# A change to a kernel

A Trainium2 kernel in raw Bass. Each change is traced through the code before it is run; then its result is given, and at the end why.

## The inputs

From the reference program:

~~~python
kernel_name = 'mk_early_fusion_d1_tok_img512_r4_22b54b'
~~~

The reference program's inputs, by name, type and shape:

~~~text
x: float32 [8, 3, 112, 112]
txt: float32 [8, 128, 128]
L0_tok_W_patch: float32 [768, 128]
L0_tok_b_patch: float32 [128]
L0_tok_pos_embed: float32 [1, 49, 128]
L0_tok_W_coord: float32 [128, 8]
L0_tok_b_coord: float32 [8]
L0_tok_W_spinor: float32 [128, 4]
L0_tok_b_spinor: float32 [4]
L0_tok_W_embed: float32 [8, 128]
L0_tok_b_embed: float32 [128]
L0_tok_ln_gamma: float32 [128]
L0_tok_ln_beta: float32 [128]
L0_tok_W_out: float32 [128, 128]
L0_tok_b_out: float32 [128]
L0_attn_W_qkv: float32 [128, 384]
L0_attn_b_qkv: float32 [384]
L0_attn_W_out: float32 [128, 128]
L0_attn_b_out: float32 [128]
L0_attn_decay_logits: float32 [8]
L0_attn_ln_g: float32 [128]
L0_attn_ln_b: float32 [128]
L0_ffn_attn_w: float32 [128, 1]
L0_ffn_attn_b: float32 [1]
L0_ffn_gate_w: float32 [128, 8]
L0_ffn_gate_b: float32 [8]
L0_ffn_w1: float32 [8, 128, 512]
L0_ffn_b1: float32 [8, 512]
L0_ffn_w2: float32 [8, 512, 128]
L0_ffn_b2: float32 [8, 128]
~~~

## The kernel

This version passes the check below. Parts that the changes do not touch are left out, as marked.

~~~python
from contextlib import ExitStack
import numpy as np
import concourse.bass as bass
from concourse import mybir
F32 = mybir.dt.float32
BF16 = mybir.dt.bfloat16
I32 = mybir.dt.int32
U32 = mybir.dt.uint32
ALU = mybir.AluOpType
ACT = mybir.ActivationFunctionType
AX_X = mybir.AxisListType.X
BATCH, CHANNELS, IMAGE, PATCH = 8, 3, 112, 16
GRID = IMAGE // PATCH
PATCHES = GRID * GRID
PATCH_DIM = CHANNELS * PATCH * PATCH
PATCH_CHUNKS = PATCH_DIM // 128
TEXT = 128
D = 128
COORDS, SPINOR = 8, 4
SPINOR_AT = 32
SEQ = PATCHES + TEXT
COLS = BATCH * SEQ
TOK_COLS = BATCH * PATCHES
TOK_HALF = TOK_COLS // 2
SPLIT = PATCH_CHUNKS // 2
HEADS = 8
HEAD = D // HEADS
EXPERTS, HIDDEN, TOP = 8, 512, 2
HID_CHUNKS = HIDDEN // 128
EPS = 1e-5
PER = 2
GROUPS = BATCH // PER
GC = PER * SEQ
BANK = 512
TILE = PER * PATCHES
TEXT_COLS = PER * TEXT
LO = 128
HI = SEQ - LO
PAIR_COLS = 2 * SEQ + 2 * HI
UNITS = BATCH * TOP
WARM_UPS = 8
LATE_GROUPS = (1, 2, 3)
MATS = [("center", D), ("coord_spinor", SPINOR_AT + SPINOR), ("embed", D), ("pos", PATCHES), ("head_mask", HEADS),
        ("tok_out", D), ("qkv", 3 * D), ("attn_out", D), ("gate", EXPERTS), ("bias_v", D), ("bias_gate", EXPERTS),
        ("block_ones", D), ("causal", LO), ("diag", BATCH * TOP), ("ones_mean", D), ("spinor_sum", D),
        ("causal_hi", HI), ("position", SEQ)]
VECS = ["b_patch", "b_coord_spinor", "b_embed", "tok_gamma", "tok_beta", "b_tok_out", "b_q", "b_k", "b_attn_out",
        "decay", "attn_gamma", "attn_beta", "pool_w", "pool_b"]
EARLY = 5
AT = {}
for _name, _n in MATS[:EARLY] + [(_v, 1) for _v in VECS] + MATS[EARLY:]:
    AT[_name] = (sum(n for _, n in AT.values()), _n)
PARAM_COLS = sum(n for _, n in AT.values())
EARLY_COLS = AT["tok_out"][0]
MID_COLS = AT["attn_out"][0]
LOADED_COLS = AT["ones_mean"][0]
CHAINS = ((0,), (1,), (2, 3))
CODES = SPINOR_AT + SPINOR
MS = D + SPINOR
W1_AT, W2_AT, B1_AT, B2_AT = 0, HIDDEN, 2 * HIDDEN, 2 * HIDDEN + HID_CHUNKS
EXPERT_COLS = B2_AT + 1
def build(nc, patches, text, w_patch, params, experts, out):
    ctx = ExitStack()
    with ctx:
        def sb(name, shape, dt=F32):
            return ctx.enter_context(nc.sbuf_tensor(name, shape, dt))
        def sem(name):
            return ctx.enter_context(nc.semaphore(name))
        prm = sb("prm", [128, LOADED_COLS])
        patch_in = sb("patch_in", [128, 2, PATCH_CHUNKS, TOK_HALF])
        patch_w = sb("patch_w", [128, PATCH_CHUNKS, D])
        expert_w = sb("expert_w", [128, EXPERTS, EXPERT_COLS])
        x_tok = sb("x_tok", [128, 2, TOK_HALF])
        ident = sb("ident", [128, 128])
        mean_tab = sb("mean_tab", [128, 128])
        code_rows = sb("code_rows", [CODES, 128])
        w_codes = sb("w_codes", [128, MS])
# ... lines 78 to 157 left out
        ps = ctx.enter_context(nc.psum_tensor("ps", [128, 8 * BANK], F32))
        def P(name):
            at, n = AT[name]
            return prm[:, at:at + n]
        def bank(k, n=GC, rows=slice(0, 128), at=0):
            return ps[rows, k * BANK + at:k * BANK + at + n]
        def gcols(t, g):
            return t[:, g * GC:(g + 1) * GC]
        def bcols(t, b):
            return t[:, b * SEQ:(b + 1) * SEQ]
        def rcols(t, b):
            return t[:, bass.ds(b * SEQ, SEQ)]
        VALUE, AV, POST_X, POST_Y = range(4, 8)
        ROW = 32
        PAIRS = HEADS // 2
        HIGH_AT = 2 * SEQ
        def row_group(j):
            return slice(ROW * j, ROW * j + ROW)
        def score_banks(n):
            two = ps[:, 2 * n * BANK:(2 * n + 2) * BANK].rearrange("p (k c) -> p k c", k=2)
            return two[:, :, 0:PAIR_COLS]
        HID_BANKS = ((0, 1), (2, 3), (AV, POST_X))
        OUT_BANKS = (VALUE, POST_Y)
        GATE_AT = PER * SEQ
        SPREAD_AT = GATE_AT + EXPERTS
        GATE_BANKS = (VALUE, 3, VALUE, VALUE)
        SPREAD_BANKS = (3, POST_Y, AV, AV)
        GATES_AT = (GATE_AT, GATE_AT, GATE_AT, SPREAD_AT)
        SPREADS_AT = (SPREAD_AT, SPREAD_AT, SPREAD_AT, SPREAD_AT + 2 * PER * TOP)
        def post_x(g):
            return (POST_X, POST_Y, POST_X, VALUE)[g]
        def out_var_bank(g):
            return 0 if g in (1, 2) else post_y(g)
        def post_y(g):
            return (POST_Y, POST_X, POST_Y, AV)[g]
        CHAIN_BANKS = ((0, 1), (2, 3), (VALUE, AV))
        SETUP_BANK = AV
        TEXT_BANKS = (POST_X, POST_Y, POST_X, POST_Y)
        QK_BANKS = ((0, 1), (POST_X, POST_Y), (POST_X, POST_Y), (POST_X, POST_Y))
        def by_batch(t, g):
            return t[:, g * GC:(g + 1) * GC].rearrange("p (b l) -> p b l", b=PER)
        def pairs_of_half(t, a):
            return t[:, a * BATCH // 2 * TEXT:(a + 1) * BATCH // 2 * TEXT].rearrange("p (b l) -> p b l", l=TEXT)
        def text_of(t, g):
            return by_batch(t, g)[:, :, PATCHES:SEQ]
        def dense(t, g):
            return t[:, g * TEXT_COLS:(g + 1) * TEXT_COLS]
        def pairs_of(flat):
            return flat.rearrange("p (b l) -> p b l", b=PER)
        def images_of(t, k):
            first, n = CHAINS[k][0], len(CHAINS[k]) * PER
            return t[:, :].rearrange("p (b l) -> p b l", b=BATCH)[:, PER * first:PER * first + n, 0:PATCHES]
        def tiles_of(t, k):
            return t[:, CHAINS[k][0]:CHAINS[k][-1] + 1, :]
        def tiles_before(k):
            return CHAINS[k][0]
        def tiles_through(k):
            return CHAINS[k][-1] + 1
        def chain_of(g):
            return g if g < 2 else 2
        def x_tile(t):
            return x_tok[:, t // 2, (t % 2) * TILE:(t % 2 + 1) * TILE]
        def rows_place(k, which, i, n=D, width=D, at=0):
            return bank(CHAIN_BANKS[k][which], n, slice(0, TILE), at=i * width + at)
        def cols_place(k, which, i):
            return bank(CHAIN_BANKS[k][which], TILE, at=i * TILE)
        def cols_of_chain(k, which):
            return bank(CHAIN_BANKS[k][which], len(CHAINS[k]) * TILE)
        def text_bank(g, at=0):
            return bank(TEXT_BANKS[g], TEXT_COLS, at=at)
        def group_decay(t):
            return t[:, :].unsqueeze(1).to_broadcast([128, PER, SEQ])
        def hid_set(u):
            return u if u < 2 else (u - 2) % 3
        def last_in_set(u):
            return u - 2 if u < 4 else u - 3
        def hid_place(u, c):
            return bank(HID_BANKS[hid_set(u)][c // 2], SEQ, at=(c % 2) * SEQ)
        def out_place(u):
            if u < 2:
                return bank(POST_Y, SEQ, at=u * SEQ)
            return bank(OUT_BANKS[u % 2], SEQ)
        patch_w_loaded = [sem(f"patch_w_loaded{n}") for n in range(2)]
# ... lines 241 to 276 left out
        tokens_turned = sem("tokens_turned")
        xn_image_ready = sem("xn_image_ready")
        image_beta_ready = sem("image_beta_ready")
        masks_ready = sem("masks_ready")
        pair_mask_ready = sem("pair_mask_ready")
# ... lines 282 to 302 left out
        text_rstd_ready = sem("text_rstd_ready")
        text_normed = sem("text_normed")
        q_done = [sem(f"q_done{n}") for n in range(4)]
        q_parts_ready = [sem(f"q_parts_ready{n}") for n in range(4)]
# ... lines 307 to 377 left out
        def _(pool):
# ... lines 379 to 395 left out
            def decay_keys(g):
                pool.wait_ge(decay_ready, 2)
                pool.wait_ge(k_elu_ready[g], 1)
                nc.gpsimd.tensor_tensor(by_batch(k_dec, g), by_batch(k_seq, g), group_decay(decay_k),
                                        ALU.mult).then_inc(k_dec_ready[g], 1)
            def multiply_sums(g):
                pool.wait_ge(q_elu_ready[g], 1)
                pool.wait_ge(k_sum_ready, PER * (g + 1))
                nc.gpsimd.tensor_tensor(gcols(qk_sum, g), gcols(q_seq, g), gcols(k_sum, g),
                                        ALU.mult).then_inc(qk_sum_ready, 1)
            def add_beta(g):
                pool.wait_ge(text_loaded[g // 2], 16)
                nc.gpsimd.tensor_scalar(text_of(h_beta, g), pairs_of(dense(h_text, g)), P("attn_beta"), None,
                                        ALU.add).then_inc(h_beta_ready, 1)
# ... lines 410 to 439 left out
            def late_exponent(g):
                pool.wait_ge(gates_shifted, g - LATE_GROUPS[0] + 1)
                nc.gpsimd.tensor_tensor(gl[:, g, 2, :], euler[:], gl[:, g, 4, :], ALU.pow).then_inc(gate_exp_ready, 1)
            def fetch(u):
                if u >= 8:
                    pool.wait_ge(eo_ready, u - 7)
                elif u >= 4:
                    pool.wait_ge(copy_scores_done, BATCH)
                e = pool.value_load(expert_of[0:1, u:u + 1], min_val=0, max_val=EXPERTS - 1)
                nc.gpsimd.tensor_copy(w_fix[u % 8], expert_w[:, bass.ds(e, 1), :].rearrange("p a n -> p (a n)"))\
                    .then_inc(w_fixed, 1)
# ... lines 451 to 466 left out
        def _(act):
# ... lines 468 to 486 left out
            def token_weights():
                act.wait_ge(tok_weights_done, 1)
                nc.scalar.activation(w_tokens[:], bank(SETUP_BANK, D), ACT.Identity).then_inc(tok_weights_ready, 1)
                nc.scalar.activation(b_tokens[:], bank(SETUP_BANK, D, slice(0, TILE), at=D), ACT.Identity)\
                    .then_inc(tok_weights_ready, 1)
            def square_text(g):
                act.wait_ge(text_centered, g + 1)
                nc.scalar.activation(dense(sq1, g), text_bank(g), ACT.Square).then_inc(text_squared, 1)
            def rstd_text(g):
                act.wait_ge(text_var_done, g + 1)
                nc.scalar.activation(dense(sq1, g), text_bank(g, TEXT_COLS), ACT.Ln, bias=eps_col[:, 0:1])\
                    .then_inc(text_log, 1)
                act.wait_ge(text_log, g + 1)
                nc.scalar.activation(dense(rstd1, g), dense(sq1, g), ACT.Exp, scale=-0.5)\
                    .then_inc(text_rstd_ready, 1)
            def spinor_square(k):
                act.wait_ge(codes_done, k + 1)
                for i, t in enumerate(CHAINS[k]):
                    nc.scalar.activation(spinor_sq[:, t, :], rows_place(k, 1, i, SPINOR, MS, at=D), ACT.Square,
                                         accum_out=k0[:, t:t + 1]).then_inc(k0_ready, 1)
            def keep_enh_cols(k):
                act.wait_ge(enh_turned, k + 1)
                nc.scalar.activation(tiles_of(enh_cols, k).rearrange("p n c -> p (n c)"), cols_of_chain(k, 0),
                                     ACT.Identity).then_inc(enh_cols_ready, 1)
            def enh_rstd(k):
                two = slice(tiles_before(k), tiles_through(k))
                act.wait_ge(enh_stats_ready, tiles_through(k))
                nc.scalar.activation(tok_rstd[:, 0, 0, two], tok_stats[:, 0, two, 1], ACT.Ln, bias=eps_col[0:TILE, 0:1])\
                    .then_inc(enh_log, 1)
                act.wait_ge(enh_log, k + 1)
                nc.scalar.activation(tok_rstd[:, 0, 1, two], tok_rstd[:, 0, 0, two], ACT.Exp, scale=-0.5)\
                    .then_inc(enh_rstd_ready, 1)
            def h_rstd(k):
                two = slice(tiles_before(k), tiles_through(k))
                act.wait_ge(h_stats_ready, tiles_through(k))
                nc.scalar.activation(tok_rstd[:, 1, 0, two], tok_stats[:, 1, two, 1], ACT.Ln, bias=eps_col[0:TILE, 0:1])\
                    .then_inc(h_log, 1)
                act.wait_ge(h_log, k + 1)
                nc.scalar.activation(tok_rstd[:, 1, 1, two], tok_rstd[:, 1, 0, two], ACT.Exp, scale=-0.5)\
                    .then_inc(h_rstd_ready, 1)
            def image_beta(k):
                act.wait_ge(h_turned, k + 1)
                nc.scalar.activation(images_of(h_beta, k), cols_of_chain(k, 1).rearrange("p (b l) -> p b l", l=PATCHES),
                                     ACT.Identity, bias=P("attn_beta")).then_inc(image_beta_ready, 1)
            def q_parts(g):
                act.wait_ge(q_done[g], 1)
                nc.scalar.activation(gcols(q_exp, g), bank(QK_BANKS[g][0]), ACT.Exp, bias=P("b_q"))\
                    .then_inc(q_parts_ready[g], 1)
                nc.scalar.activation(gcols(q_seq, g), bank(QK_BANKS[g][0]), ACT.Relu, bias=P("b_q"))\
                    .then_inc(q_parts_ready[g], 1)
            def k_parts(g):
                act.wait_ge(k_done[g], 1)
                nc.scalar.activation(gcols(k_exp, g), bank(QK_BANKS[g][1]), ACT.Exp, bias=P("b_k"))\
                    .then_inc(k_parts_ready[g], 1)
                nc.scalar.activation(gcols(k_seq, g), bank(QK_BANKS[g][1]), ACT.Relu, bias=P("b_k"))\
                    .then_inc(k_parts_ready[g], 1)
            decays()
            token_weights()
            square_text(0)
            spinor_square(0)
            spinor_square(1)
            square_text(1)
            keep_enh_cols(0)
            enh_rstd(0)
            keep_enh_cols(1)
            enh_rstd(1)
            rstd_text(0)
            h_rstd(0)
            h_rstd(1)
            rstd_text(1)
            image_beta(0)
            image_beta(1)
            q_parts(0)
            spinor_square(2)
            k_parts(0)
            keep_enh_cols(2)
            enh_rstd(2)
            q_parts(1)
            h_rstd(2)
            k_parts(1)
            def copy_late(b):
                act.wait_ge(copy_scores_done, b + 1)
                nc.scalar.activation(s_all[b % 2][:, 2:4, :], score_banks(1), ACT.Identity).then_inc(copied, 1)
            def den_reciprocal(g):
                act.wait_ge(den_done, g + 1)
                nc.scalar.activation(den_log[g % 2][:], bank(VALUE), ACT.Ln, bias=eps_col[:, 1:2],
                                     scale=float(HEAD) ** -0.5)\
                    .then_inc(den_log_ready, 1)
                act.wait_ge(den_log_ready, g + 1)
                nc.scalar.activation(gcols(rden, g), den_log[g % 2][:], ACT.Exp, scale=-1.0)\
                    .then_inc(rden_ready, 1)
            def square_out(g):
                act.wait_ge(out_done, g + 1)
                nc.scalar.activation(sq2[:, g % 2, :], bank(post_x(g)), ACT.Square, bias=out_stat[:, 3:4])\
                    .then_inc(out_squared, 1)
            def rstd_out(g):
                act.wait_ge(out_var_done, g + 1)
                nc.scalar.activation(sq2[:, g % 2, :], bank(out_var_bank(g)), ACT.Ln, bias=eps_col[:, 0:1])\
                    .then_inc(out_log, 1)
                act.wait_ge(out_log, g + 1)
                nc.scalar.activation(rstd2[:, g % 2, :], sq2[:, g % 2, :], ACT.Exp, scale=-0.5)\
                    .then_inc(out_rstd_ready, 1)
            def square_h1(g):
                act.wait_ge(h1_centered, g + 1)
                nc.scalar.activation(sq2[:, g % 2, :], bank(post_y(g)), ACT.Square).then_inc(h1_squared, 1)
            def rstd_h1(g):
                act.wait_ge(h1_var_done, g + 1)
                nc.scalar.activation(sq2[:, g % 2, :], bank(post_x(g)), ACT.Ln, bias=eps_col[:, 0:1])\
                    .then_inc(h1_log, 1)
                act.wait_ge(h1_log, g + 1)
                nc.scalar.activation(rstd2[:, g % 2, :], sq2[:, g % 2, :], ACT.Exp, scale=-0.5)\
                    .then_inc(h1_rstd_ready, 1)
            def exp_pool(g):
                act.wait_ge(score_bias_ready, g + 1)
                for b in (PER * g, PER * g + 1):
                    nc.scalar.activation(bcols(pool_exp, b), bank(post_x(g), SEQ, at=(b % PER) * SEQ), ACT.Exp,
                                         bias=score_bias[:, b:b + 1], accum_out=exp_sum[:, b:b + 1])\
                        .then_inc(pool_exp_ready, 1)
            def gelu_hidden(u):
                if u >= 3:
                    act.wait_ge(down_done, u - 2)
                for c in range(HID_CHUNKS):
                    if c % 2 == 0:
                        act.wait_ge(up_done, u * 2 + (c // 2 + 1))
                    nc.scalar.activation(hid[u % 3][:, c, :], hid_place(u, c), ACT.Gelu,
                                         bias=w_fix[u % 8][:, B1_AT + c:B1_AT + c + 1]).then_inc(hid_ready, 1)
            def exp_gate(g):
                act.wait_ge(gate_shift_ready, g + 1)
                nc.scalar.activation(gl[:, g, 2, :], gl[:, g, 0, :], ACT.Exp, bias=gl[:, g, 1, 0:1],
                                     accum_out=gl[:, g, 1, 1:2]).then_inc(gate_exp_ready, 1)
            image_beta(2)
            copy_late(0)
            square_text(2)
            square_text(3)
            rstd_text(2)
            copy_late(1)
            rstd_text(3)
            den_reciprocal(0)
            q_parts(2)
            k_parts(2)
            copy_late(2)
            den_reciprocal(1)
            q_parts(3)
            k_parts(3)
            copy_late(3)
            square_out(0)
            rstd_out(0)
            copy_late(4)
            den_reciprocal(2)
            square_h1(0)
            rstd_h1(0)
# ... lines 638 to 664 left out
            def gelu_out(u):
                act.wait_ge(down_done, max(u + 1, 2))
                if u >= 2:
                    act.wait_ge(acc_ready, u - 1)
                nc.scalar.activation(eo[u % 2], out_place(u), ACT.Gelu,
                                     bias=w_fix[u % 8][:, B2_AT:B2_AT + 1]).then_inc(eo_ready, 1)
# ... lines 671 to 676 left out
        def _(dve):
# ... lines 678 to 697 left out
            def code_weights():
                dve.wait_ge(code_rows_done, 1)
                dve.tensor_copy(code_rows[:], bank(SETUP_BANK, 128, slice(0, CODES))).then_inc(code_rows_ready, 1)
                dve.tensor_tensor(manifold_col[:], P("b_embed"), bank(SETUP_BANK, 1, at=D), ALU.add)\
                    .then_inc(code_rows_ready, 1)
                dve.wait_ge(code_rows_ready, 2)
                dve.tensor_scalar(manifold_bias[:], ones[:, 0:TILE], manifold_col[:], None, ALU.mult)\
                    .then_inc(manifold_bias_ready, 1)
            def keep_code_weights():
                dve.wait_ge(w_codes_done, 1)
                dve.tensor_copy(w_codes[:, 0:D], bank(SETUP_BANK, D)).then_inc(w_codes_ready, 1)
            def token_gamma():
                dve.wait_ge(mid_params_loaded, 16)
                dve.tensor_scalar(w_gamma[:], P("tok_out"), P("tok_gamma"), None, ALU.mult).then_inc(w_gamma_ready, 1)
            def projection_weights():
                dve.wait_ge(params_loaded, 16)
                dve.reduce_sum(out_stat[:, 0:1], P("attn_out"), axis=AX_X).then_inc(w_out_step, 1)
                dve.tensor_scalar(pool_w128[:], ones[:, 0:128], P("pool_w"), None, ALU.mult).then_inc(w_out_step, 1)
                dve.wait_ge(w_out_step, 2)
                dve.tensor_scalar(out_stat[:, 1:2], out_stat[:, 0:1], 1.0 / D, None, ALU.mult)\
                    .then_inc(w_out_step, 1)
                dve.wait_ge(w_out_step, 3)
                dve.tensor_scalar(w_out_c[:], P("attn_out"), out_stat[:, 1:2], None, ALU.subtract)\
                    .then_inc(w_out_step, 1)
            def decay_tables():
                dve.wait_ge(decay_ready, 2)
                dve.wait_ge(pair_mask_ready, 1)
                for r in range(2):
                    dve.tensor_scalar(decay_pair[:, r, :], decay_q[:], pair_mask[:, r:r + 1], float(HEAD) ** -0.5,
                                      ALU.mult, ALU.mult).then_inc(pair_decay_ready, 1)
            def projection_bias():
                dve.wait_ge(v_done, 1)
                dve.tensor_tensor(out_stat[:, 3:4], P("b_attn_out"), bank(VALUE, 1, at=2 * D), ALU.subtract)\
                    .then_inc(w_out_step, 1)
            def add_positions(t):
                a, i = t // 2, t % 2
                dve.wait_ge(embed_done, a + 1)
                dve.scalar_tensor_tensor(out=pairs_of(x_tile(t)), in0=pairs_of(bank(VALUE, TILE, at=i * TILE)),
                                         scalar=P("b_patch"),
                                         in1=P("pos").unsqueeze(1).to_broadcast([128, PER, PATCHES]),
                                         op0=ALU.add, op1=ALU.add).then_inc(x_ready, 1)
            def keep_x_rows(k):
                n = len(CHAINS[k])
                dve.wait_ge(x_split, k + 1)
                dve.tensor_copy(tiles_of(x_rows, k).rearrange("p n c -> p (n c)"),
                                bank(CHAIN_BANKS[k][0], n * D, slice(0, TILE))).then_inc(x_kept, 1)
            def enhance(k):
                dve.wait_ge(x_kept, k + 1)
                for i, t in enumerate(CHAINS[k]):
                    dve.wait_ge(k0_ready, tiles_through(k))
                    dve.scalar_tensor_tensor(out=enh_rows[:, t, :], in0=rows_place(k, 1, i, D, MS), scalar=k0[:, t:t + 1],
                                             in1=x_rows[:, t, :], op0=ALU.mult, op1=ALU.add).then_inc(enh_ready, 1)
            def enh_stats(k):
                for t in CHAINS[k]:
                    dve.wait_ge(enh_ready, t + 1)
                    dve.bn_stats(tok_sums[:, 0, t, :], enh_rows[:, t, :]).then_inc(enh_summed, 1)
                for t in CHAINS[k]:
                    dve.wait_ge(enh_summed, t + 1)
                    dve.bn_aggr(tok_stats[:, 0, t, :], tok_sums[:, 0, t, :]).then_inc(enh_stats_ready, 1)
            def tokens(k):
                if k == 0:
                    dve.wait_ge(tok_weights_ready, 2)
                dve.wait_ge(enh_rstd_ready, k + 1)
                dve.wait_ge(tokens_done, k + 1)
                for i, t in enumerate(CHAINS[k]):
                    dve.scalar_tensor_tensor(out=h_rows[:, t, :], in0=rows_place(k, 1, i), scalar=tok_rstd[:, 0, 1, t:t + 1],
                                             in1=b_tokens[:], op0=ALU.mult, op1=ALU.add).then_inc(h_rows_ready, 1)
            def h_stats(k):
                for t in CHAINS[k]:
                    dve.wait_ge(h_rows_ready, t + 1)
                    dve.bn_stats(tok_sums[:, 1, t, :], h_rows[:, t, :]).then_inc(h_summed, 1)
                for t in CHAINS[k]:
                    dve.wait_ge(h_summed, t + 1)
                    dve.bn_aggr(tok_stats[:, 1, t, :], tok_sums[:, 1, t, :]).then_inc(h_stats_ready, 1)
            def normalize_tokens(k):
                dve.wait_ge(h_rstd_ready, k + 1)
                for t in CHAINS[k]:
                    dve.tensor_scalar(x_rows[:, t, :], h_rows[:, t, :], tok_stats[:, 1, t, 0:1], tok_rstd[:, 1, 1, t:t + 1],
                                      ALU.subtract, ALU.mult).then_inc(tokens_normed, 1)
            def keep_image(k):
                dve.wait_ge(tokens_turned, k + 1)
                dve.tensor_copy(images_of(xn, k), cols_of_chain(k, 0).rearrange("p (b l) -> p b l", l=PATCHES))\
                    .then_inc(xn_image_ready, 1)
            def normalize_text(g):
                dve.wait_ge(text_rstd_ready, g + 1)
                dve.tensor_tensor(text_of(xn, g), pairs_of(text_bank(g)), pairs_of(dense(rstd1, g)),
                                  ALU.mult).then_inc(text_normed, 1)
            def elu_q(g):
                dve.wait_ge(q_parts_ready[g], 2)
                dve.scalar_tensor_tensor(out=gcols(q_seq, g), in0=gcols(q_exp, g), scalar=1.0, in1=gcols(q_seq, g),
                                         op0=ALU.min, op1=ALU.add).then_inc(q_elu_ready[g], 1)
            def pair_queries(g):
                shape = [128, 2, PER, SEQ]
                dve.wait_ge(pair_decay_ready, 2)
                dve.wait_ge(q_elu_ready[g], 1)
                dve.tensor_tensor(q_pair[:, :, g * GC:(g + 1) * GC].rearrange("p r (b l) -> p r b l", b=PER),
                                  by_batch(q_seq, g).unsqueeze(1).to_broadcast(shape),
                                  decay_pair[:].unsqueeze(2).to_broadcast(shape), ALU.mult).then_inc(q_pair_ready[g], 1)
            def elu_k(g):
                dve.wait_ge(k_parts_ready[g], 2)
                dve.scalar_tensor_tensor(out=gcols(k_seq, g), in0=gcols(k_exp, g), scalar=1.0, in1=gcols(k_seq, g),
                                         op0=ALU.min, op1=ALU.add).then_inc(k_elu_ready[g], 1)
            def decay_keys(g):
                dve.wait_ge(k_elu_ready[g], 1)
                dve.tensor_tensor(by_batch(k_dec, g), by_batch(k_seq, g), group_decay(decay_k),
                                  ALU.mult).then_inc(k_dec_ready[g], 1)
            def running_sums(b):
                dve.wait_ge(k_elu_ready[b // PER], 1)
                dve.tensor_tensor_scan(bcols(k_sum, b), lam[:, 3:4].to_broadcast([128, SEQ]), bcols(k_seq, b), 0.0,
                                       ALU.mult, ALU.add).then_inc(k_sum_ready, 1)
            code_weights()
            token_gamma()
            keep_code_weights()
            decay_tables()
            add_positions(0)
            add_positions(1)
            keep_x_rows(0)
            enhance(0)
            keep_x_rows(1)
            enhance(1)
            enh_stats(0)
            enh_stats(1)
            tokens(0)
            h_stats(0)
            tokens(1)
            h_stats(1)
            normalize_text(0)
            normalize_tokens(0)
            keep_image(0)
            normalize_tokens(1)
            keep_image(1)
            add_positions(2)
            add_positions(3)
            normalize_text(1)
            keep_x_rows(2)
            enhance(2)
            enh_stats(2)
            elu_q(0)
            pair_queries(0)
            elu_k(0)
            decay_keys(0)
            tokens(2)
            h_stats(2)
            elu_q(1)
            normalize_tokens(2)
            keep_image(2)
            elu_k(1)
            pair_queries(1)
            projection_weights()
            def add_value_bias(b):
                dve.wait_ge(v_done, b + 1)
                if b >= 2:
                    dve.wait_ge(av_done, b - 1)
                if b == 0:
                    dve.wait_ge(bias_v_ready, 1)
                halves = v_all[b % 2][:].rearrange("p (j r) (a c) -> p j (r a) c", r=2, a=2)[:, :, 0:4:3, :]
                dve.tensor_tensor(halves, bank(VALUE, 2 * D).rearrange("p (j r c) -> p j r c", r=2, c=HEAD),
                                  bias_v2[:].rearrange("p (j r c) -> p j r c", r=2, c=HEAD),
                                  ALU.add).then_inc(v_ready, 1)
            def mask(b):
                dve.wait_ge(mask_scores_done, b + 1)
                if b == 0:
                    dve.wait_ge(masks_ready, 3)
                dve.tensor_tensor(s_all[b % 2][:, 0:2, :], score_banks(0),
                                  mask_all[:].unsqueeze(1).to_broadcast([128, 2, PAIR_COLS]),
                                  ALU.mult).then_inc(masked, 1)
            def divide(b):
                dve.wait_ge(rden_ready, b // PER + 1)
                dve.wait_ge(av_done, b + 1)
                dve.tensor_tensor(bcols(att, b), bank(AV, SEQ), bcols(rden, b), ALU.mult).then_inc(att_ready, 1)
            def residual(g):
                dve.wait_ge(out_rstd_ready, g + 1)
# ... lines 870 to 873 left out
                dve.wait_ge(h_beta_ready, g + 1)
                dve.wait_ge(image_beta_ready, chain_of(g) + 1)
                dve.wait_ge(out_mul, g + 1)
                dve.scalar_tensor_tensor(out=gcols(h1, g), in0=attn_x[:, g % 2, :], scalar=P("attn_gamma"),
                                         in1=gcols(h_beta, g), op0=ALU.mult, op1=ALU.add).then_inc(h1_ready, 1)
            def normalize_h1(g):
                dve.wait_ge(h1_rstd_ready, g + 1)
                dve.tensor_tensor(gcols(xn3, g), bank(post_y(g)), rstd2[:, g % 2, :], ALU.mult).then_inc(h1_normed, 1)
# ... lines 882 to 900 left out
            def gate_logits(g):
                dve.wait_ge(gate_done, g + 1 if g < 2 else GROUPS)
                dve.tensor_tensor(gl[:, g, 0, :], bank(GATE_BANKS[g], EXPERTS, slice(0, PER), at=GATES_AT[g]),
                                  P("bias_gate")[0:PER, :], ALU.add).then_inc(gate_logits_ready, 1)
                dve.wait_ge(gate_logits_ready, g + 1)
                dve.tensor_reduce(gl[:, g, 1, 0:1], gl[:, g, 0, :], axis=AX_X, op=ALU.max, negate=True)\
                    .then_inc(gate_shift_ready, 1)
# ... lines 908 to 941 left out
            def shift_gates(g):
                dve.wait_ge(gate_shift_ready, g + 1)
                dve.tensor_scalar(gl[:, g, 4, :], gl[:, g, 0, :], gl[:, g, 1, 0:1], None, ALU.add)\
                    .then_inc(gates_shifted, 1)
            def sum_gates(g):
                dve.wait_ge(gate_exp_ready, g + 1)
                dve.reduce_sum(gl[:, g, 1, 1:2], gl[:, g, 2, :], axis=AX_X).then_inc(gates_summed, 1)
            def keep_gates(g):
                n = PER * TOP
                dve.wait_ge(gate_bcast_done, g + 1 if g < 2 else GROUPS)
                src, at = SPREAD_BANKS[g], SPREADS_AT[g]
                dve.tensor_copy(gate_all[:, g * n:(g + 1) * n], bank(src, n, at=at)).then_inc(gates_ready, 1)
                dve.tensor_copy(expert_of[:, g * n:(g + 1) * n], bank(src, n, slice(0, 1), at=at + n))\
                    .then_inc(gates_ready, 1)
# ... lines 956 to 1010 left out
            def combine(b):
                u = 2 * b
                dve.wait_ge(eo_ready, u + 1)
                dve.scalar_tensor_tensor(out=acc, in0=eo[0], scalar=gate_all[:, u:u + 1], in1=bcols(h1, b),
                                         op0=ALU.mult, op1=ALU.add).then_inc(acc_ready, 1)
            def combine_last(b):
                u = 2 * b + 1
                dve.wait_ge(acc_ready, u)
                dve.wait_ge(eo_ready, u + 1)
                dve.scalar_tensor_tensor(out=bcols(out_sb, b), in0=eo[1], scalar=gate_all[:, u:u + 1], in1=acc,
                                         op0=ALU.mult, op1=ALU.add).then_inc(acc_ready, 1)
                dve.wait_ge(acc_ready, u + 1)
# ... lines 1023 to 1051 left out
        def _(pe):
            def mm(*args, **kw):
                return nc.tensor.matmul(*args, **kw)
# ... lines 1055 to 1057 left out
            def keep_warm(products, at):
                for _ in range(products):
                    mm(bank(at, SEQ), ones[:, 0:128], ones[:], start=True, stop=True)
            def embed(a, first, end):
                if a == 1 and first == 0:
                    pe.wait_ge(x_ready, 2)
                for c in range(first, end):
                    if c % SPLIT == 0:
                        pe.wait_ge(patches_loaded[a][c // SPLIT], 16)
                        pe.wait_ge(patch_w_loaded[c // SPLIT], 16)
                    last = mm(bank(VALUE, TOK_HALF), patch_w[:, c, :], patch_in[:, a, c, :], start=(c == 0),
                              stop=(c == PATCH_CHUNKS - 1))
                if end == PATCH_CHUNKS:
                    last.then_inc(embed_done, 1)
            def turn_codes():
                pe.wait_ge(ident_ready, 2)
                mm(bank(SETUP_BANK, 128, slice(0, CODES)), P("coord_spinor"), ident[:], start=True, stop=True)
                mm(bank(SETUP_BANK, 1, at=D), P("embed")[0:CODES, :], P("b_coord_spinor")[0:CODES, :], start=True,
                   stop=True).then_inc(code_rows_done, 1)
            def fuse_codes():
                pe.wait_ge(code_rows_ready, 2)
                mm(bank(SETUP_BANK, D), code_rows[:], P("embed")[0:CODES, :], start=True, stop=True)\
                    .then_inc(w_codes_done, 1)
            def fuse_tokens():
                pe.wait_ge(w_gamma_ready, 1)
                pe.wait_ge(bias_rows_ready, 2)
                pe.wait_ge(w_codes_ready, 1)
                mm(bank(SETUP_BANK, D), center, w_gamma[:], start=True, stop=True)
                mm(bank(SETUP_BANK, D, slice(0, TILE), at=D), beta_rows[:], P("tok_out"), start=True, stop=False)
                mm(bank(SETUP_BANK, D, slice(0, TILE), at=D), out_bias_rows[:], ident[:], start=False, stop=True)\
                    .then_inc(tok_weights_done, 1)
            def code_biases(k):
                if k == 0:
                    pe.wait_ge(manifold_bias_ready, 1)
                    pe.wait_ge(code_bias_ready, 1)
                elif k == 2:
                    pe.wait_ge(tok_weights_ready, 2)
                for i in range(len(CHAINS[k])):
                    mm(rows_place(k, 1, i, D, MS), manifold_bias[:], ident[:], start=(i == 0), stop=False)
                    mm(rows_place(k, 1, i, SPINOR, MS, at=D), code_bias[:], ident[0:CODES, SPINOR_AT:CODES], start=False,
                       stop=False)
            def split_tokens(k):
                pe.wait_ge(x_ready, tiles_through(k))
                for i, t in enumerate(CHAINS[k]):
                    rows = mm(rows_place(k, 0, i), x_tile(t), ident[:], start=True, stop=True)
                rows.then_inc(x_split, 1)
                if k == 0:
                    pe.wait_ge(w_codes_ready, 1)
                    pe.wait_ge(spinor_w_ready, 1)
                for i, t in enumerate(CHAINS[k]):
                    codes = mm(rows_place(k, 1, i, MS, MS), x_tile(t), w_codes[:], start=False,
                               stop=(i == len(CHAINS[k]) - 1))
                codes.then_inc(codes_done, 1)
            def turn_enhanced(k):
                pe.wait_ge(x_kept, k + 1)
                for i, t in enumerate(CHAINS[k]):
                    pe.wait_ge(enh_ready, t + 1)
                    turned = mm(cols_place(k, 0, i), enh_rows[:, t, :], ident[0:TILE, 0:TILE], start=True, stop=True)
                turned.then_inc(enh_turned, 1)
            def project_tokens(k):
                pe.wait_ge(enh_cols_ready, k + 1)
                if k == 0:
                    pe.wait_ge(tok_weights_ready, 2)
                for i, t in enumerate(CHAINS[k]):
                    rows = mm(rows_place(k, 1, i), enh_cols[:, t, :], w_tokens[:], start=True, stop=True)
                rows.then_inc(tokens_done, 1)
            def turn_h(k):
                for i, t in enumerate(CHAINS[k]):
                    pe.wait_ge(h_rows_ready, tiles_through(k))
                    turned = mm(cols_place(k, 1, i), h_rows[:, t, :], ident[0:TILE, 0:TILE], start=True, stop=True)
                turned.then_inc(h_turned, 1)
            def turn_tokens(k):
                for i, t in enumerate(CHAINS[k]):
                    pe.wait_ge(tokens_normed, t + 1)
                    turned = mm(cols_place(k, 0, i), x_rows[:, t, :], ident[0:TILE, 0:TILE], start=True, stop=True)
                turned.then_inc(tokens_turned, 1)
            def center_text(g):
                pe.wait_ge(text_loaded[g // 2], 16)
                if g == 2:
                    pe.wait_ge(q_parts_ready[1], 2)
                elif g == 3:
                    pe.wait_ge(k_parts_ready[1], 2)
                mm(text_bank(g), center, dense(h_text, g), start=True, stop=True).then_inc(text_centered, 1)
            def variance_text(g):
                pe.wait_ge(text_squared, g + 1)
                mm(text_bank(g, TEXT_COLS), mean, dense(sq1, g), start=True, stop=True).then_inc(text_var_done, 1)
            def project_qk(g):
                pe.wait_ge(xn_image_ready, chain_of(g) + 1)
                pe.wait_ge(text_normed, g + 1)
                if g == 0:
                    pe.wait_ge(image_beta_ready, 1)
                elif g == 1:
                    pe.wait_ge(text_normed, 2)
                elif g == 2:
                    pe.wait_ge(text_normed, 4)
                else:
                    pe.wait_ge(q_parts_ready[2], 2)
                mm(bank(QK_BANKS[g][0]), qkv[:, 0:D], gcols(xn, g), start=True, stop=True).then_inc(q_done[g], 1)
                if g == 3:
                    pe.wait_ge(k_parts_ready[2], 2)
                mm(bank(QK_BANKS[g][1]), qkv[:, D:2 * D], gcols(xn, g), start=True, stop=True).then_inc(k_done[g], 1)
            pe.wait_ge(setup_vec, 3)
            keep_warm(WARM_UPS, POST_Y)
            embed(0, 0, SPLIT)
            pe.wait_ge(early_params_loaded, 16)
            turn_codes()
            embed(0, SPLIT, PATCH_CHUNKS)
            fuse_codes()
            center_text(0)
            pe.wait_ge(mid_params_loaded, 16)
            fuse_tokens()
            code_biases(0)
            split_tokens(0)
            code_biases(1)
            split_tokens(1)
            center_text(1)
            variance_text(0)
            turn_enhanced(0)
            turn_enhanced(1)
            embed(1, 0, 2)
            project_tokens(0)
            project_tokens(1)
            variance_text(1)
            embed(1, 2, 4)
            turn_h(0)
            embed(1, 4, PATCH_CHUNKS)
            turn_h(1)
            turn_tokens(0)
            turn_tokens(1)
            project_qk(0)
            code_biases(2)
            split_tokens(2)
            project_qk(1)
            turn_enhanced(2)
            project_tokens(2)
            pe.wait_ge(params_loaded, 16)
            def denominators(g):
                pe.wait_ge(qk_sum_ready, g + 1)
                pe.wait_ge(v_ready, (2, 3, 5, 7)[g])
                mm(bank(VALUE), P("block_ones"), gcols(qk_sum, g), start=True, stop=True).then_inc(den_done, 1)
            def values(b):
                if b == 0:
                    pe.wait_ge(xn_image_ready, 3)
                else:
                    pe.wait_ge(v_ready, b)
                if b == 1:
                    pe.wait_ge(w_out_step, 5)
                if b in (2, 3, 5, 7):
                    pe.wait_ge(den_log_ready, (2, 3, 5, 7).index(b) + 1)
                at = b * SEQ
                mm(bank(VALUE, D), xn[:, at:at + LO], qkv[:, 2 * D:3 * D], start=True, stop=True)
                if b == 0:
                    mm(bank(VALUE, 1, at=2 * D), mean, P("b_attn_out"), start=True, stop=True)
                mm(bank(VALUE, D, at=D), xn[:, at + HI:at + SEQ], qkv[:, 2 * D:3 * D], start=True, stop=True)\
                    .then_inc(v_done, 1)
            def scores(b):
                at = b * SEQ
                if b % PER == 0:
                    pe.wait_ge(q_pair_ready[b // PER], 1)
                    pe.wait_ge(k_dec_ready[b // PER], 1)
                if b == 0:
                    pe.wait_ge(image_beta_ready, 2)
                    pe.wait_ge(xn_image_ready, 2)
                else:
                    pe.wait_ge(masked, b)
                    pe.wait_ge(copied, b)
                if b == 6:
                    pe.wait_ge(out_log, 2)
                for j in range(PAIRS):
                    mm(bank(j, 2 * SEQ), k_dec[row_group(j), at:at + LO], q_pair[row_group(j), :, at:at + SEQ],
                       start=True, stop=True)
                for j in range(PAIRS):
                    high = mm(bank(j, 2 * HI, at=HIGH_AT), k_dec[row_group(j), at + HI:at + SEQ],
                              q_pair[row_group(j), :, at + LO:at + SEQ], start=True, stop=True)
                    if j == 1:
                        high.then_inc(mask_scores_done, 1)
                high.then_inc(copy_scores_done, 1)
            def attend(b):
                pe.wait_ge(v_ready, b + 1)
                pe.wait_ge(masked, b + 1)
                pe.wait_ge(late_masked, 3 * b + 3)
                if b == 0:
                    pe.wait_ge(image_beta_ready, 3)
                else:
                    pe.wait_ge(att_ready, b)
                p = b % 2
                for r in range(2):
                    for j in range(PAIRS):
                        mm(bank(AV, SEQ, row_group(j)), v_all[p][:, 2 * j + r, :],
                           s_all[p][:, j, r * SEQ:(r + 1) * SEQ], start=(r == 0), stop=False)
                    for j in range(PAIRS):
                        last = mm(bank(AV, HI, row_group(j), at=LO), v_all[p][:, HEADS + 2 * j + r, :],
                                  s_all[p][:, j, HIGH_AT + r * HI:HIGH_AT + (r + 1) * HI], start=False, stop=(r == 1))
                last.then_inc(av_done, 1)
            def project_out(g):
                pe.wait_ge(att_ready, PER * (g + 1))
                if g == 0:
                    pe.wait_ge(q_parts_ready[3], 2)
                elif g < GROUPS - 1:
                    pe.wait_ge(h1_normed, g)
                mm(bank(post_x(g)), w_out_c[:], gcols(att, g), start=True, stop=True).then_inc(out_done, 1)
            def variance_out(g):
                pe.wait_ge(out_squared, g + 1)
                if g == 0:
                    pe.wait_ge(k_parts_ready[3], 2)
                elif g < GROUPS - 1:
                    pe.wait_ge(masked, (6, BATCH)[g - 1])
                mm(bank(out_var_bank(g)), mean, sq2[:, g % 2, :], start=True, stop=True).then_inc(out_var_done, 1)
            def center_h1(g):
                pe.wait_ge(h1_ready, g + 1)
                if g in (1, 2):
                    pe.wait_ge(pool_exp_ready, PER * g)
                mm(bank(post_y(g)), center, gcols(h1, g), start=True, stop=True).then_inc(h1_centered, 1)
            def variance_h1(g):
                pe.wait_ge(h1_squared, g + 1)
                mm(bank(post_x(g)), mean, sq2[:, g % 2, :], start=True, stop=True).then_inc(h1_var_done, 1)
            def pool_scores(g):
                pe.wait_ge(h1_normed, g + 1)
                mm(bank(post_x(g)), pool_w128[:], gcols(xn3, g), start=True, stop=True).then_inc(score_done, 1)
            def gates(g):
                pe.wait_ge(pooled_ready, g + 1)
                if g == 0:
                    pe.wait_ge(v_ready, BATCH)
                elif g == 1:
                    pe.wait_ge(gates_ready, 2)
                elif g == GROUPS - 2:
                    pe.wait_ge(pool_exp_ready, BATCH)
                mm(bank(GATE_BANKS[g], EXPERTS, slice(0, PER), at=GATES_AT[g]), pooled[:, PER * g:PER * g + PER], P("gate"),
                   start=True, stop=True).then_inc(gate_done, 1)
            def spread_gates(g):
                pe.wait_ge(gate_rows_ready, 2 * (g + 1))
                if g == 0:
                    pe.wait_ge(copied, BATCH)
                elif g == 1:
                    pe.wait_ge(h1_normed, GROUPS - 1)
                elif g == GROUPS - 2:
                    pe.wait_ge(hid_ready, 5 * HID_CHUNKS)
                mm(bank(SPREAD_BANKS[g], 2 * PER * TOP, at=SPREADS_AT[g]), ones[0:PER, 0:128],
                   gate_rows[:, g, :, :].rearrange("p k n -> p (k n)"), start=True, stop=True)\
                    .then_inc(gate_bcast_done, 1)
            scores(0)
            turn_h(2)
            turn_tokens(2)
            center_text(2)
            center_text(3)
            values(0)
            variance_text(2)
            values(1)
            variance_text(3)
            scores(1)
            denominators(0)
            attend(0)
            project_qk(2)
            values(2)
            scores(2)
            denominators(1)
            attend(1)
            project_qk(3)
            values(3)
            scores(3)
            attend(2)
            project_out(0)
            values(4)
# ... lines 1321 to 1347 left out
            def up(u):
                pe.wait_ge(w_fixed, u + 1)
                if u == 4:
                    pe.wait_ge(h1_normed, GROUPS)
                    pe.wait_ge(pool_exp_ready, PER * (last))
                elif u >= 2:
                    pe.wait_ge(hid_ready, HID_CHUNKS * (last_in_set(u) + 1))
                if u == 7:
# ... lines 1356 to 1361 left out
            def down(u):
                pe.wait_ge(hid_ready, u * HID_CHUNKS + HID_CHUNKS)
                if u == 1:
                    pe.wait_ge(gates_ready, 4)
                elif u == 2:
                    pe.wait_ge(gate_logits_ready, GROUPS)
                elif u >= 3:
                    pe.wait_ge(eo_ready, u - 1)
                for c in range(HID_CHUNKS):
# ... lines 1371 to 1408 left out
def _param_array(t):
    prm = np.zeros((128, PARAM_COLS), np.float32)
    def put(name, a, row=0):
        at, n = AT[name]
        a = np.asarray(a, np.float32)
        a = a[:, None] if a.ndim == 1 else a
        prm[row:row + a.shape[0], at:at + a.shape[1]] = a
    at, _ = AT["coord_spinor"]
# ... lines 1417 to 1453 left out
def kernel(**inputs):
# ... lines 1455 to 1471 left out
    args = [nc.dram_tensor(k, a.shape, mybir.dt.from_np(a.dtype), kind="ExternalInput").ap()
            for k, a in arrays.items()]
    out = nc.dram_tensor("out", (D, COLS), F32, kind="ExternalOutput").ap()
# ... lines 1475 to 1478 left out
~~~

## The check

Each version is built for the chip and then run in the instruction-level simulator with its race detector on. The run must end, and the outputs must be finite and agree with the reference within bounds. A version can fail by a data race, a semaphore race, a deadlock, NaN or inf, wrong values, a read of memory that it has not written, or a refusal by the build. The simulator fills memory that was never written with NaN and refuses most reads of bytes that still belong to an earlier tile.

## Change 1, to the kernel above

~~~diff
--- before.py
+++ after.py
@@ -54,7 +54,7 @@
 EARLY_COLS = AT["tok_out"][0]
 MID_COLS = AT["attn_out"][0]
 LOADED_COLS = AT["ones_mean"][0]
-CHAINS = ((0,), (1,), (2, 3))
+CHAINS = ((0, 1), (2, 3))
 CODES = SPINOR_AT + SPINOR
 MS = D + SPINOR
 W1_AT, W2_AT, B1_AT, B2_AT = 0, HIDDEN, 2 * HIDDEN, 2 * HIDDEN + HID_CHUNKS
@@ -190,9 +190,9 @@
             return 0 if g in (1, 2) else post_y(g)
         def post_y(g):
             return (POST_Y, POST_X, POST_Y, AV)[g]
-        CHAIN_BANKS = ((0, 1), (2, 3), (VALUE, AV))
+        CHAIN_BANKS = ((0, 1), (VALUE, AV))
         SETUP_BANK = AV
-        TEXT_BANKS = (POST_X, POST_Y, POST_X, POST_Y)
+        TEXT_BANKS = (2, 3, POST_X, POST_Y)
         QK_BANKS = ((0, 1), (POST_X, POST_Y), (POST_X, POST_Y), (POST_X, POST_Y))
         def by_batch(t, g):
             return t[:, g * GC:(g + 1) * GC].rearrange("p (b l) -> p b l", b=PER)
@@ -214,7 +214,7 @@
         def tiles_through(k):
             return CHAINS[k][-1] + 1
         def chain_of(g):
-            return g if g < 2 else 2
+            return g // 2
         def x_tile(t):
             return x_tok[:, t // 2, (t % 2) * TILE:(t % 2 + 1) * TILE]
         def rows_place(k, which, i, n=D, width=D, at=0):
@@ -544,25 +544,20 @@
             token_weights()
             square_text(0)
             spinor_square(0)
-            spinor_square(1)
             square_text(1)
             keep_enh_cols(0)
             enh_rstd(0)
+            rstd_text(0)
+            h_rstd(0)
+            rstd_text(1)
+            image_beta(0)
+            q_parts(0)
+            spinor_square(1)
+            k_parts(0)
             keep_enh_cols(1)
             enh_rstd(1)
-            rstd_text(0)
-            h_rstd(0)
+            q_parts(1)
             h_rstd(1)
-            rstd_text(1)
-            image_beta(0)
-            image_beta(1)
-            q_parts(0)
-            spinor_square(2)
-            k_parts(0)
-            keep_enh_cols(2)
-            enh_rstd(2)
-            q_parts(1)
-            h_rstd(2)
             k_parts(1)
             def copy_late(b):
                 act.wait_ge(copy_scores_done, b + 1)
@@ -614,7 +609,7 @@
                 act.wait_ge(gate_shift_ready, g + 1)
                 nc.scalar.activation(gl[:, g, 2, :], gl[:, g, 0, :], ACT.Exp, bias=gl[:, g, 1, 0:1],
                                      accum_out=gl[:, g, 1, 1:2]).then_inc(gate_exp_ready, 1)
-            image_beta(2)
+            image_beta(1)
             copy_late(0)
             square_text(2)
             square_text(3)
@@ -813,34 +808,27 @@
             add_positions(1)
             keep_x_rows(0)
             enhance(0)
-            keep_x_rows(1)
-            enhance(1)
             enh_stats(0)
-            enh_stats(1)
             tokens(0)
             h_stats(0)
-            tokens(1)
-            h_stats(1)
             normalize_text(0)
             normalize_tokens(0)
             keep_image(0)
-            normalize_tokens(1)
-            keep_image(1)
             add_positions(2)
             add_positions(3)
             normalize_text(1)
-            keep_x_rows(2)
-            enhance(2)
-            enh_stats(2)
+            keep_x_rows(1)
+            enhance(1)
+            enh_stats(1)
             elu_q(0)
             pair_queries(0)
             elu_k(0)
             decay_keys(0)
-            tokens(2)
-            h_stats(2)
+            tokens(1)
+            h_stats(1)
             elu_q(1)
-            normalize_tokens(2)
-            keep_image(2)
+            normalize_tokens(1)
+            keep_image(1)
             elu_k(1)
             pair_queries(1)
             projection_weights()
@@ -1090,7 +1078,7 @@
                 if k == 0:
                     pe.wait_ge(manifold_bias_ready, 1)
                     pe.wait_ge(code_bias_ready, 1)
-                elif k == 2:
+                else:
                     pe.wait_ge(tok_weights_ready, 2)
                 for i in range(len(CHAINS[k])):
                     mm(rows_place(k, 1, i, D, MS), manifold_bias[:], ident[:], start=(i == 0), stop=False)
@@ -1146,11 +1134,9 @@
                 pe.wait_ge(text_normed, g + 1)
                 if g == 0:
                     pe.wait_ge(image_beta_ready, 1)
-                elif g == 1:
-                    pe.wait_ge(text_normed, 2)
                 elif g == 2:
                     pe.wait_ge(text_normed, 4)
-                else:
+                elif g == 3:
                     pe.wait_ge(q_parts_ready[2], 2)
                 mm(bank(QK_BANKS[g][0]), qkv[:, 0:D], gcols(xn, g), start=True, stop=True).then_inc(q_done[g], 1)
                 if g == 3:
@@ -1168,28 +1154,22 @@
             fuse_tokens()
             code_biases(0)
             split_tokens(0)
-            code_biases(1)
-            split_tokens(1)
             center_text(1)
             variance_text(0)
             turn_enhanced(0)
-            turn_enhanced(1)
             embed(1, 0, 2)
             project_tokens(0)
-            project_tokens(1)
             variance_text(1)
             embed(1, 2, 4)
             turn_h(0)
             embed(1, 4, PATCH_CHUNKS)
-            turn_h(1)
             turn_tokens(0)
-            turn_tokens(1)
             project_qk(0)
-            code_biases(2)
-            split_tokens(2)
+            code_biases(1)
+            split_tokens(1)
             project_qk(1)
-            turn_enhanced(2)
-            project_tokens(2)
+            turn_enhanced(1)
+            project_tokens(1)
             pe.wait_ge(params_loaded, 16)
             def denominators(g):
                 pe.wait_ge(qk_sum_ready, g + 1)
@@ -1197,7 +1177,7 @@
                 mm(bank(VALUE), P("block_ones"), gcols(qk_sum, g), start=True, stop=True).then_inc(den_done, 1)
             def values(b):
                 if b == 0:
-                    pe.wait_ge(xn_image_ready, 3)
+                    pe.wait_ge(xn_image_ready, 2)
                 else:
                     pe.wait_ge(v_ready, b)
                 if b == 1:
@@ -1216,8 +1196,7 @@
                     pe.wait_ge(q_pair_ready[b // PER], 1)
                     pe.wait_ge(k_dec_ready[b // PER], 1)
                 if b == 0:
-                    pe.wait_ge(image_beta_ready, 2)
-                    pe.wait_ge(xn_image_ready, 2)
+                    pe.wait_ge(text_normed, 2)
                 else:
                     pe.wait_ge(masked, b)
                     pe.wait_ge(copied, b)
@@ -1237,7 +1216,7 @@
                 pe.wait_ge(masked, b + 1)
                 pe.wait_ge(late_masked, 3 * b + 3)
                 if b == 0:
-                    pe.wait_ge(image_beta_ready, 3)
+                    pe.wait_ge(image_beta_ready, 2)
                 else:
                     pe.wait_ge(att_ready, b)
                 p = b % 2
@@ -1296,8 +1275,8 @@
                    gate_rows[:, g, :, :].rearrange("p k n -> p (k n)"), start=True, stop=True)\
                     .then_inc(gate_bcast_done, 1)
             scores(0)
-            turn_h(2)
-            turn_tokens(2)
+            turn_h(1)
+            turn_tokens(1)
             center_text(2)
             center_text(3)
             values(0)
~~~

### Trace

1. The hunks in order.
 - `CHAINS` becomes `((0, 1), (2, 3))`.
 - `CHAIN_BANKS` becomes (0,1), (VALUE,AV), and `TEXT_BANKS` becomes (2, 3, 6, 7).
 - `chain_of` becomes `g // 2`.
 - The ACT list drops one chain's calls, renumbers the rest and moves some; `image_beta(2)` becomes `image_beta(1)`.
 - The DVE list has the same merge.
 - `code_biases` takes its `tok_weights_ready` wait for k=1.
 - `project_qk` drops the redundant g=1 `text_normed` wait, and the g=3 wait stays.
 - The PE list loses the third chain.
 - `values(0)` waits for `xn_image_ready` 2, `scores(0)` for `text_normed` 2, and `attend(0)` for `image_beta_ready` 2.
 - The PE tail calls `turn_h(1)`, `turn_tokens(1)`.

2. Shapes of chain 0, now two tiles. TILE=98, SEQ=177, MS=132. `keep_x_rows(0)` reads 256 columns of bank 0. The codes take 264 columns of bank 1. `cols_of_chain` is 196 columns, and with l=49 that is 4 blocks. `images_of(xn, 0)` has first=0, n=4 and shape [128,4,49], so they match. For k=1, first=2, so the slice starts at image 4, and n=4. Everything stays below 512 columns.

3. Does the second tile's bias matmul in bank 1 accumulate on stale data? `start=(i == 0)` is true once. It clears the bank's bits over the quadrants written; 98 rows round up to 4 quadrants. The Trainium skill's PSUM page says a matmul without the first flag then overwrites where the bit is clear. The spinor columns 128..131 and tile 1's 132..263 are clear, so each is overwritten, and the later codes matmul (start False) adds. No group in the bank starts again before the codes are done. Sound.

4. Bank 1 afterwards. ACT `spinor_square(0)` reads it after `codes_done` 1 and raises `k0_ready` to 2. DVE `enhance(0)` waits `k0_ready` for `tiles_through(0)`=2, so the two readers never overlap in the bank. `project_tokens(0)` writes it after `enh_cols_ready` 1, which follows `enh_turned` 1, which follows `enh_ready` 2. DVE `tokens(0)` reads it after `tokens_done` 1. `turn_h(0)` waits `h_rows_ready` 2, both reads done, before rewriting. `image_beta(0)` reads after `h_turned` 1.

5. Bank 0. `turn_enhanced(0)` waits `x_kept` 1 after the row copy. `keep_enh_cols(0)` reads; PE has waited `enh_cols_ready` before `turn_tokens(0)`. `keep_image(0)` reads after `tokens_turned` 1. `project_qk(0)` writes bank 0 after `xn_image_ready` 1 and bank 1 after `image_beta_ready` 1. Both are released.

6. Text banks 2 and 3. Does anything else touch them early? Chain banks no longer name them, and their only later writer is `scores(0)`, with j=0..3. Readers: `square_text`, then Ln over columns 256..511, then `normalize_text`. The variance matmul waits `text_squared`. Its start flag clears bits, not the centred data. `scores(0)` waits `text_normed` 2, which follows `text_rstd_ready` 2 and so every ACT read. Banks 0 and 1 there: `q_pair_ready[0]` follows `q_elu_ready[0]` and `q_parts_ready[0]` 2; `k_dec_ready[0]` follows `k_parts_ready[0]` 2. All four banks are free when it writes.

7. Banks 6 and 7. The first non-warm writer is now `project_qk(1)`. Warm-up writes to 7 are by PE and are never read; the skill's PSUM page says matmul writes land in issue order. `center_text(2)` waits `q_parts_ready[1]` 2 and `center_text(3)` waits `k_parts_ready[1]` 2. `project_qk(2)` waits `text_normed` 4. The removed g=1 wait equals the generic `text_normed, g + 1` = 2.

8. Does `project_qk(1)` read unwritten `xn`? It needs `xn_image_ready` `chain_of(1)+1`=1. `keep_image(0)` now writes images 0..3 in one instruction, so group 1's patches are there; its text is covered by `text_normed` 2. Groups 2 and 3 wait for 2, from `keep_image(1)`. `residual` waits `image_beta_ready` 1,1,2,2, matching `image_beta(0)` on images 0..3 and `image_beta(1)` on 4..7.

9. Chain 1 in VALUE and AV. `code_biases(1)` writes AV after `tok_weights_ready` 2, which is ACT's last setup read; the DVE setup reads were closed by `code_rows_ready` 2 and `w_codes_ready` 1. `split_tokens(1)` writes VALUE after `x_ready` 4, when all `add_positions` reads are done. `values(0)` needs `xn_image_ready` 2, the final VALUE reader of the chain. `attend(0)` needs `image_beta_ready` 2, the final AV reader. The new totals are exactly 2 and 2, so neither threshold is unreachable nor early.

10. Deadlock walk, first part.
 - PE `split_tokens(0)` needs `x_ready` 2 from DVE `add_positions(0..1)`.
 - ACT `spinor_square(0)` serves `enhance(0)`. `square_text(1)` needs `center_text(1)`, which PE issues unblocked after the split.
 - PE `turn_enhanced(0)` feeds ACT `keep_enh_cols(0)`; `enh_rstd(0)` needs `enh_stats_ready` 2 from DVE.
 - PE `project_tokens(0)` feeds DVE `tokens(0)`. ACT `rstd_text(0)`, then `h_rstd(0)` waits `h_stats_ready` 2.
 - ACT `rstd_text(1)` needs `variance_text(1)`, fed by `text_squared` 2. `image_beta(0)` needs `turn_h(0)`.
 - DVE `normalize_text(0)`, `normalize_tokens(0)`, and PE `turn_tokens(0)` let `keep_image(0)` run. PE `project_qk(0)` goes on.

11. Deadlock walk, second part.
 - ACT `q_parts(0)` follows; `spinor_square(1)` waits `codes_done` 2 from `split_tokens(1)`, which needs DVE `add_positions(3)`, issued before `normalize_text(1)`. No cycle.
 - PE `project_qk(1)` needs `text_normed` 2, and DVE gets there before `keep_x_rows(1)`.
 - DVE `enhance(1)` waits `k0_ready` 4; ACT reaches it after `q_parts(0)`. `elu_k(0)` waits `k_parts(0)`, next on ACT.
 - ACT `keep_enh_cols(1)` waits `turn_enhanced(1)`; `enh_rstd(1)` waits DVE `enh_stats(1)`, already ahead of `elu_q(0)`.
 - `tokens(1)` gets `tokens_done` 2. ACT `q_parts(1)`, `h_rstd(1)` with `h_stats_ready` 4.
 - PE `scores(0)` needs only group 0 results and parameters, then `turn_h(1)` serves ACT `image_beta(1)`; `turn_tokens(1)` needs `tokens_normed` 4 and feeds `keep_image(1)`.
 - `center_text(2)` needs `q_parts(1)`, ahead of `image_beta(1)` on ACT. The lists close.

12. Same-engine data on DVE after the shorter list: `enh_stats(0)` waits `enh_ready` per tile, `bn_aggr` waits `enh_summed`, `h_stats` waits `h_rows_ready`. `normalize_tokens(0)` reads `tok_stats` after `h_rstd_ready` 1, raised after `h_stats_ready` 2, and its overwrite of `x_rows` comes after `enh_ready` 2 was observed. No removed call carried another's wait.

13. The left-out lines cannot be checked for further uses of the chain counts; the verdict does not rest on them.

14. Weighing: no fault was met. The riskiest new access is `scores(0)` writing banks 2 and 3 where text groups 0 and 1 now live; `pe.wait_ge(text_normed, 2)` closes it. The next is group 1's projection on a single image copy, closed by `xn_image_ready` 1 covering images 0..3. The forecast is a pass.

Verdict before the run: it passes the check (chance of passing: 91 in 100).

### Result

The version passed the check. It also gave the right result on a Trainium2 chip.

## Why change 1 passed

A near version deadlocked:

~~~text
DeadlockException: Deadlock detected!
simulate(): machine quiescent with 29 timeline(s) still parked — deadlock:
  core 0 I-104: parked on SemWait { wait: SyncWait { sync_type: semaphore, id: 161, ant_name: Some("k_elu_ready1"), wait_mode: sem_ge_imm, wait_value: Some(1), wait_reg: None }, receive_overhead_ns: 35 }
  core 0 I-1357: parked on SemWait { wait: SyncWait { sync_type: semaphore, id: 188, ant_name: Some("q_parts_ready2"), wait_mode: sem_ge_imm, wait_value: Some(2), wait_reg: None }, receive_overhead_ns: 29 }
[cut]
~~~

From that version to this one:

~~~diff
--- before.py
+++ after.py
@@ -1137,5 +1137,5 @@
                 elif g == 2:
                     pe.wait_ge(text_normed, 4)
-                else:
+                elif g == 3:
                     pe.wait_ge(q_parts_ready[2], 2)
                 mm(bank(QK_BANKS[g][0]), qkv[:, 0:D], gcols(xn, g), start=True, stop=True).then_inc(q_done[g], 1)
~~~

The place that could most easily break is the branch chain in `project_qk`. The change drops `elif g == 1:`, so the last branch must not catch g=1. Here it reads `elif g == 3:`, so g=1 waits only for `xn_image_ready` 1 and `text_normed` 2.

In the near version the branch is `else:`, which takes g=1 as well as g=3. `project_qk(1)` then waits for `q_parts_ready[2]` to reach 2. Only `q_parts(2)` raises it, after `act.wait_ge(q_done[2], 1)`. `q_done[2]` comes from `project_qk(2)`, which PE issues after `project_qk(1)`, so the wait can never be met.

The message shows I-1357 parked on `q_parts_ready2` with value 2. It names no engine; likely this is PE in `project_qk(1)`. I-104, parked on `k_elu_ready1`, fits the result: without `k_done[1]`, neither `k_parts(1)` nor `elu_k(1)` finishes. Likely it is a consumer of the group 1 keys.

The rule comes from the code: a wait must not precede, on its own engine's queue, the instruction that its increment depends on. Before the change, g=1 had its own branch. For g=3 the wait is sound, because `project_qk(2)` stands earlier on PE.

The trace in hindsight. Steps 7 and 11 decided it: the dropped g=1 wait equals the generic `text_normed` 2, and `project_qk(1)` is walked with that wait alone. The trace never tests which groups reach the `q_parts_ready[2]` branch; step 1 says only that the g=3 wait stays.

Step 6 is false in "their only later writer is `scores(0)`": later `scores` calls write banks 2 and 3, and `gates(1)` and `spread_gates(0)` write bank 3.

Step 11 is false in "needs only group 0 results and parameters": `scores(0)` also waits for `text_normed` 2, a group 1 result. DVE reaches it earlier, so the walk still closes.

Step 13 leaves unprinted uses open; the simulator pass covers them there, and the chip gave the right result in its own run.

To carry over. When a group's branch is removed from an if/elif chain of waits, list which indices now fall into the last branch, and check that no wait there depends on an instruction later on the same engine's queue.
